# A change to a kernel

A Trainium2 kernel in raw Bass. Each change is traced through the code before it is run; then its result is given, and at the end why.

## The inputs

From the reference program:

~~~python
kernel_name = 'mk_gnn_resnorm_d4_gnn_r8_19ff22'
~~~

The reference program's inputs, by name, type and shape:

~~~text
x: float32 [6250, 128]
src: int32 [206250]
dst: int32 [206250]
edge_attr_128: float32 [206250, 128]
L0_gnn_W1: float32 [256, 512]
L0_gnn_b1: float32 [512]
L0_gnn_W2: float32 [512, 128]
L0_gnn_b2: float32 [128]
L1_gnn_WQ: float32 [128, 128]
L1_gnn_bQ: float32 [128]
L1_gnn_WK: float32 [128, 128]
L1_gnn_bK: float32 [128]
L1_gnn_WV: float32 [128, 128]
L1_gnn_bV: float32 [128]
L1_gnn_WO: float32 [128, 128]
L1_gnn_bO: float32 [128]
L1_gnn_W1: float32 [128, 128]
L1_gnn_b1: float32 [128]
L1_gnn_W2: float32 [128, 128]
L1_gnn_b2: float32 [128]
L1_gnn_ln1_g: float32 [128]
L1_gnn_ln1_b: float32 [128]
L1_gnn_ln2_g: float32 [128]
L1_gnn_ln2_b: float32 [128]
L2_gnn_We1: float32 [256, 128]
L2_gnn_be1: float32 [128]
L2_gnn_We2: float32 [128, 128]
L2_gnn_be2: float32 [128]
L2_gnn_Wn1: float32 [256, 128]
L2_gnn_bn1: float32 [128]
L2_gnn_Wn2: float32 [128, 128]
L2_gnn_bn2: float32 [128]
L3_gnn_W: float32 [128, 128]
L3_gnn_b: float32 [128]
~~~

## The kernel

This version passes the check below. Parts that the changes do not touch are left out, as marked.

~~~python
from contextlib import ExitStack
import concourse.bass as bass
from concourse import mybir
P = 128
D = 128
HEADS = 8
HEAD = D // HEADS
HIDDEN = 512
G = 31
SC = G * P
W = P
U = 1
# ... lines 13 to 32 left out
def gnn_program(nc, xT, edge_attr, src_index, src_id, dst_id, dst_rows, consts,
                w1, w2, wqkv, wo, aw1, aw2, we1, we2, wn1, wn2, w3t, vectors, row_bqkv, row_be1, row_be2, out):
    NODES = xT.shape[1]
    NG = src_id.shape[1] // G
# ... lines 37 to 40 left out
    NB = HI - 3
    SELF = NB
    BUCKETS = NB + 1
    TILES = -(-BUCKETS // 4) * 4
# ... lines 45 to 49 left out
    assert SPR <= P and E >= SC and HI <= P and NG >= 4 and NODES < 2 ** 15 and BUCKETS <= 50
    ctx = ExitStack()
    with ctx:
        def sb(name, shape, dt=F32, scope=ctx):
            return scope.enter_context(nc.sbuf_tensor(name, shape, dt))
        def sem(name):
            return ctx.enter_context(nc.semaphore(name))
# ... lines 57 to 61 left out
        ident = cst[:, 0:P]
        centre_m = cst[:, 2 * P:3 * P]
        iota = cst[:, 3 * P + W:4 * P + W]
# ... lines 65 to 75 left out
        before = sb("before", [G, G], BF16)
# ... lines 77 to 106 left out
        ps = ctx.enter_context(nc.psum_tensor("ps", [P, 8, 512], F32))
# ... lines 108 to 127 left out
        def over_chunks(row, n):
            return row.unsqueeze(1).broadcast_to([P, n, row.shape[1]])
        def over_columns(col, n):
            return col.unsqueeze(2).broadcast_to([P, col.shape[1], n])
# ... lines 132 to 146 left out
        rel = sb("rel", [P, NG, G], scope=sort_scope)
# ... lines 148 to 154 left out
        def targets_of_pass(dve, done, by):
            dve.tensor_scalar(flat(inside), flat(rel), float(P), None, ALU.is_lt).then_inc(moved0, by)
            dve.wait_ge(moved0, done + by)
            dve.scalar_tensor_tensor(flat(inside), flat(rel), 0.0, flat(inside), ALU.is_ge, ALU.mult).then_inc(moved0, by)
# ... lines 159 to 161 left out
            dve.tensor_scalar(flat(dr1), flat(rel), 1.0, None, ALU.add).then_inc(moved0, by)
            dve.wait_ge(moved0, done + MOVE * by)
        with ExitStack() as prep_scope:
# ... lines 165 to 173 left out
            with nc.Block("prepare") as block:
                @block.sync
                def _(sp):
# ... lines 177 to 188 left out
                    sp.dma_start(sort_rel, rel[:, :, :]).then_inc(sort_stored, 16)
# ... lines 190 to 195 left out
                def _(dve):
# ... lines 197 to 210 left out
                    dve.tensor_scalar(iota1[:, :], iota, 1.0, None, ALU.add).then_inc(const_set, 1)
                    dve.tensor_copy(ident_b[:, :], ident).then_inc(const_set, 1)
                    dve.wait_ge(const_set, 14)
                    dve.tensor_scalar(lower[:, :], iota, lane[:, :], None, ALU.is_gt).then_inc(const_set, 1)
                    dve.tensor_scalar(before[:, :], iota[0:G, 0:G], lane[0:G, :], None, ALU.is_gt).then_inc(const_set, 1)
# ... lines 216 to 218 left out
                    dve.tensor_tensor(low_sb[0:SPR, 4:8], low_sb[0:SPR, 4:8], low_sb[0:SPR, 0:4],
                                      ALU.subtract).then_inc(dst_minmax, 1)
                    dve.tensor_copy(src_f[:, :], src_e[:, :]).then_inc(split_ids, 1)
                    dve.tensor_copy(flat(rel), dst_e[:, :]).then_inc(split_ids, 1)
                    dve.tensor_scalar(parts_e, src_e[:, :], 7, None, ALU.arith_shift_right).then_inc(split_ids, 1)
                    dve.wait_ge(split_ids, 3)
                    dve.tensor_tensor(same_e, src_f[:, :], flat(rel), ALU.is_equal).then_inc(split_ids, 1)
                    dve.tensor_copy(flat(bucket0), parts_e).then_inc(split_ids, 1)
                    dve.wait_ge(split_ids, 5)
                    dve.scalar_tensor_tensor(flat(lo1), flat(bucket0), float(-P), src_f[:, :], ALU.mult,
                                             ALU.add).then_inc(range_max, 1)
                    dve.wait_ge(range_max, 1)
                    dve.tensor_scalar(src_f[:, :], flat(bucket0), -1.0, float(SELF), ALU.mult,
                                      ALU.add).then_inc(range_max, 1)
                    dve.wait_ge(range_max, 2)
                    dve.tensor_scalar(flat(lo1), flat(lo1), 1.0, None, ALU.add).then_inc(split_ids, 1)
                    dve.tensor_tensor(src_f[:, :], src_f[:, :], same_e, ALU.mult).then_inc(range_max, 1)
                    dve.wait_ge(range_max, 3)
                    dve.tensor_tensor(flat(bucket0), flat(bucket0), src_f[:, :], ALU.add).then_inc(split_ids, 1)
                    dve.wait_ge(low_ready, 1)
                    dve.tensor_tensor(rel[:, :, :], rel[:, :, :],
                                      ps[:, 2, 0:NG].unsqueeze(2).broadcast_to([P, NG, G]),
                                      ALU.subtract).then_inc(range_max, 1)
                    dve.tensor_copy(base0[:, :], ps[0:1, 0, 0:NG]).then_inc(passes_set, 1)
                    dve.tensor_reduce(small[:, 0:1], ps[0:1, 1, 0:NG], AX.X, ALU.max).then_inc(passes_set, 1)
                    dve.wait_ge(passes_set, 2)
                    dve.tensor_scalar(base[:, :], base0[:, :], float(NODES - W), None, ALU.min).then_inc(passes_set, 1)
                    dve.tensor_copy(small_i[:, 0:1], small[:, 0:1]).then_inc(passes_set, 1)
                    dve.wait_ge(passes_set, 4)
                    dve.tensor_scalar(small_i[:, 1:2], small_i[:, 0:1], 7, None,
                                      ALU.arith_shift_right).then_inc(passes_set, 1)
                    dve.wait_ge(passes_set, 5)
                    dve.tensor_scalar(loops[:, 0:1], small_i[:, 1:2], float(PAIRS), float(PAIRS),
                                      ALU.mult, ALU.add).then_inc(passes_set, 1)
                    dve.tensor_scalar(n_passes[:, 0:1], small_i[:, 1:2], 1.0, None, ALU.add).then_inc(passes_set, 1)
                    dve.wait_ge(range_max, 4)
                    dve.wait_ge(split_ids, 7)
                    targets_of_pass(dve, 0, 1)
                    dve.wait_ge(loaded, 16 * prep_dma)
                    dve.tensor_scalar(wqkv_sb[:, 0:D], wqkv_sb[:, 0:D], HEAD ** -0.5, None, ALU.mult).then_inc(wq_scaled, 1)
                    dve.tensor_scalar(bqkv_sb[:, 0:D], bqkv_sb[:, 0:D], HEAD ** -0.5, None, ALU.mult).then_inc(wq_scaled, 1)
                    dve.wait_ge(biases_spread, 1)
                    dve.tensor_copy(bias_qkv[:, :], ps[:, 3, 0:3 * D]).then_inc(wq_scaled, 1)
                    dve.tensor_copy(bias_ab[:, :], ps[:, 4, 0:2 * D]).then_inc(wq_scaled, 1)
                @block.tensor
                def _(pe):
                    pe.wait_ge(const_set, 16)
                    pe.wait_ge(rows_loaded, 64)
                    pe.wait_ge(dst_minmax, 3)
                    for c in range(4):
                        cols = slice(c * SPR, (c + 1) * SPR)
                        nc.tensor.matmul(ps[0:1, 0, cols], low_sb[0:SPR, c:c + 1], ident[0:SPR, 0:SPR],
                                         start=True, stop=True)
                        nc.tensor.matmul(ps[0:1, 1, cols], low_sb[0:SPR, 4 + c:5 + c], ident[0:SPR, 0:SPR],
                                         start=True, stop=True)
                        last = nc.tensor.matmul(ps[:, 2, cols], low_sb[0:SPR, c:c + 1].broadcast_to([SPR, P]),
                                                ident[0:SPR, 0:SPR], start=True, stop=True)
                    last.then_inc(low_ready, 1)
                    pe.wait_ge(loaded, 16 * prep_dma)
                    pe.wait_ge(wq_scaled, 2)
                    nc.tensor.matmul(ps[:, 3, 0:3 * D], ones[0:1, 0:P], bqkv_sb[:, :], start=True, stop=True)
                    nc.tensor.matmul(ps[:, 4, 0:2 * D], ones[0:1, 0:P], be1_sb[:, :],
                                     start=True, stop=True).then_inc(biases_spread, 1)
        edges_in = [sem(f"edges_in{b}") for b in range(2)]
        hot0 = sem("hot0")
        vals_kept = sem("vals_kept")
        summed0 = sem("summed0")
        added0 = sem("added0")
        bucketed = sem("bucketed")
        totals_ps = sem("totals_ps")
        totals_sb = sem("totals_sb")
        prefixed = sem("prefixed")
        picked = sem("picked")
        ranked = sem("ranked")
        paid = sem("paid")
        coded = sem("coded")
        rank_spread = sem("rank_spread")
        listed = sem("listed")
        turned_ps = sem("turned_ps")
        kept = sem("kept")
# ... lines 299 to 305 stand in the diff
        GP = G + 1
        assert GP == 32 and 8 * BUCKETS <= 512 and 2 * TILES <= P
        def buckets_dve(dve, hot, ids):
            return dve.tensor_tensor(hot[:, 0:G, :], over_chunks(iota1[:, 0:BUCKETS], G), over_columns(ids, BUCKETS),
                                     ALU.is_equal)
        def totals_pe(hot):
            for c in range(G):
                last = nc.tensor.matmul(TOTALS, band[:, G - 1 - c:2 * G - 1 - c], hot[:, c, :],
                                        start=(c == 0), stop=(c == G - 1))
            return last
        def prefix_pe(hot, totals):
            for q in range(4):
                nc.tensor.matmul(PREFIX[:, q, :], lower[:, :], hot[:, 8 * q:8 * q + 8, :].rearrange("p c b -> p (c b)"),
                                 start=True, stop=False, skip_group_check=True)
                for c in range(max(8 * q, 1), min(8 * q + 8, G)):
                    at = (c - 8 * q) * BUCKETS
                    last = nc.tensor.matmul(PREFIX[:, q, at:at + BUCKETS], before[:, c:c + 1].broadcast_to([G, P]),
                                            totals, start=False, stop=(c == min(8 * q + 8, G) - 1),
                                            skip_group_check=True)
            return last
        def pick_dve(dve, chosen, hot):
            return dve.tensor_tensor(chosen[:, :, :].rearrange("p (q c) b -> p q (c b)", q=4), PREFIX,
                                     hot[:, :, :].rearrange("p (q c) b -> p q (c b)", q=4), ALU.mult)
        def codes_pe(rank_hot, pay):
            for c in range(G):
                last = nc.tensor.matmul(CODES, rank_hot[:, c, :], pay[:, c, :, :].rearrange("p w b -> p (w b)"),
                                        start=(c == 0), stop=(c == G - 1))
            return last
        def ranks_dve(dve, chosen, rank):
            return dve.tensor_reduce(rank, chosen[:, :, :], AX.X, ALU.add)
        def rank_hot_dve(dve, rank_hot, rank):
            return dve.tensor_tensor(rank_hot[:, :, :], over_chunks(iota, G), over_columns(rank, P), ALU.is_equal)
        def pay_with(eng, pay, hot, vals):
            for w in range(2):
                last = eng.tensor_tensor(pay[:, :, w, :], hot[:, 0:G, :], over_columns(vals[w], BUCKETS), ALU.mult)
            return last
        with ExitStack() as scope:
            edges = [sb(f"edges{b}", [P, G, D], scope=scope) for b in range(2)]
            dst_hot = [sb(f"dst_hot{b}", [P, G, P], scope=scope) for b in range(2)]
            bucket_hot = [sb(f"bucket_hot{b}", [P, GP, BUCKETS], BF16, scope=scope) for b in range(2)]
            chosen = sb("chosen", [P, GP, BUCKETS], scope=scope)
            rank_all = sb("rank_all", [P, NG, GP], scope=scope)
            rank_hot = sb("rank_hot", [P, G, P], BF16, scope=scope)
            vals = [sb(f"vals{b}", [P, 2, G], BF16, scope=scope) for b in range(2)]
            pay = sb("pay", [P, G, 2, BUCKETS], BF16, scope=scope)
            totals = sb("totals", [G, BUCKETS], BF16, scope=scope)
            list_b = [sb(f"list_b{b}", [P, 2, TILES], BF16, scope=scope) for b in range(2)]
            list_i = [sb(f"list_i{b}", [2 * TILES, P], I16, scope=scope) for b in range(2)]
            rank_max = sb("rank_max", [P, 2], scope=scope)
            row_max = sb("row_max", [1, 8], scope=scope)
            row_i = sb("row_i", [1, 4], I32, scope=scope)
            def of_group(t, g):
                return t[:, ds(g, 1), :].rearrange("p s g -> p (s g)")
            with nc.Block("edge_sums_and_lists") as block:
                @block.sync
                def _(sp):
                    total = passes0(sp)
                    sp.sem_inc(summed0, 2)
                    with sp.Fori(0, total, PAIRS) as first:
                        def load(j, b, at):
                            sp.wait_ge(summed0, j + 1)
                            sp.sem_inc(sp_waited, 1)
                            sp.dma_start(edges[b][:, :, :], edge_attr[at, :].rearrange("(p c) f -> p c f", c=G)
                                         ).then_inc(edges_in[b], 16)
                        with sp.Fori(0, PAIRS - 2) as i:
                            for b in range(2):
                                load((first + i) * 2 + b, b, ds((i * 2 + b) * SC, SC))
                        for g in range(NG - 4, NG):
                            at = min(g * SC, E - SC)
                            load(first * 2 + g, g % 2, slice(at, at + SC))
                @block.gpsimd
                def _(pool):
                    total = passes0(pool)
                    with pool.Fori(0, total) as i:
                        for b in range(2):
                            pool.wait_ge(vals_kept, i * 2 + b + 1)
                            pool.wait_ge(bucketed, i * 2 + b + 1)
                            pool.wait_ge(coded, i * 2 + b + 1)
                            pool.sem_inc(pool_waited, 1)
                            pay_with(pool, pay, bucket_hot[b], [vals[b][:, w, :] for w in range(2)]).then_inc(paid, 1)
                @block.scalar
                def _(act):
                    total = passes0(act)
                    act.sem_inc(totals_sb, 1)
                    act.sem_inc(turned_sb, 1)
                    act.sem_inc(paid, 1)
                    for b in range(2):
                        act.sem_inc(lists_out[b], 16)
                    def vals_step(j, g, b):
                        act.wait_ge(paid, j)
                        act.activation(vals[b][:, 0, :], of_group(dr1, g), ACT.Copy)
                        act.activation(vals[b][:, 1, :], of_group(lo1, g), ACT.Copy).then_inc(vals_kept, 1)
                    def totals_step(j):
                        act.wait_ge(totals_ps, j + 1)
                        act.wait_ge(prefixed, j + 1)
                        act.activation(totals[:, :], TOTALS, ACT.Copy).then_inc(totals_sb, 1)
                    def list_step(j, b):
                        act.wait_ge(coded, j + 2)
                        act.activation(list_b[b][:, :, 0:BUCKETS], CODES.rearrange("p (w t) -> p w t", w=2), ACT.Copy
                                       ).then_inc(listed, 1)
                    def turned_step(j, pair, g, b):
                        act.wait_ge(listed, j + 1)
                        act.activation(slots[:, ds(g, 1), :, :].rearrange("p s w t -> p (s w) t"), list_b[b][:, :, :],
                                       ACT.Copy)
                        act.wait_ge(turned_ps, j + 1)
                        act.wait_ge(lists_out[b], pair * 16 + 16)
                        act.activation(list_i[b][:, :], TURNED, ACT.Copy).then_inc(turned_sb, 1)
                        act.wait_ge(turned_sb, j + 2)
                        act.dma_start(lists[ds(g, 1), :, :].rearrange("s w (t p) -> (s w t) p", p=P), list_i[b][:, :]
                                      ).then_inc(lists_out[b], 16)
                    with act.Fori(0, total, PAIRS) as first:
                        act.wait_ge(moved, first + 1)
                        act.wait_ge(paid, first * 2 + 1)
                        act.activation(vals[0][:, 0, :], of_group(dr1, 0), ACT.Copy)
                        act.activation(vals[0][:, 1, :], of_group(lo1, 0), ACT.Copy).then_inc(vals_kept, 1)
                        totals_step(first * 2)
                        vals_step(first * 2 + 1, 1, 1)
                        totals_step(first * 2 + 1)
                        list_step(first * 2, 0)
                        with act.Fori(0, PAIRS - 1) as i:
                            for d in range(2):
                                g = i * 2 + 1 + d
                                j = first * 2 + g
                                turned_step(j - 1, first + i, g - 1, d)
                                vals_step(j + 1, g + 1, d)
                                totals_step(j + 1)
                                list_step(j, 1 - d)
                        turned_step(first * 2 + NG - 2, first + PAIRS - 1, NG - 2, 0)
                        list_step(first * 2 + NG - 1, 1)
                        turned_step(first * 2 + NG - 1, first + PAIRS - 1, NG - 1, 1)
                    for b in range(2):
                        act.wait_ge(lists_out[b], total * 16 + 16)
                        act.sem_inc(act_waited, 1)
                @block.vector
                def _(dve):
                    total = passes0(dve)
                    dve.sem_inc(added0, 2)
                    dve.sem_inc(ranked, 1)
                    dve.memset(rank_max[:, :], 0.0).then_inc(moved0, 1)
                    for b in range(2):
# ... lines 446 to 458 stand in the diff
                        pick_dve(dve, chosen, bucket_hot[b]).then_inc(picked, 1)
                        dve.wait_ge(picked, j + 1)
                        ranks_dve(dve, chosen, of_group(rank_all, g)).then_inc(ranked, 1)
                        if ahead:
                            bucket_step(j + 1, g + 1, 1 - b)
                        dve.wait_ge(ranked, j + 2)
                        dve.wait_ge(coded, j + 1)
                        rank_hot_dve(dve, rank_hot, rank_all[:, ds(g, 1), 0:G].rearrange("p s g -> p (s g)")
                                     ).then_inc(rank_spread, 1)
                        if ahead:
                            target_step(j + 1, g + 1, 1 - b)
                    def add_step(j, g, b):
                        at = window_start(mybir.EngineType.DVE, g)
                        dve.wait_ge(summed0, j + 3)
                        dve.wait_ge(added0, j + 2)
                        dve.tensor_tensor(acc[:, ds(at, P)], acc[:, ds(at, P)], ps[:, b, 0:P], ALU.add).then_inc(added0, 1)
                    with dve.Fori(0, total, PAIRS) as first:
                        dve.wait_ge(paid, first * 2 + 1)
                        buckets_dve(dve, bucket_hot[0], of_group(bucket, 0)).then_inc(bucketed, 1)
                        target_step(first * 2, 0, 0)
                        rank_step(first * 2, 0, 0, True)
                        add_step(first * 2, 0, 0)
                        with dve.Fori(0, PAIRS - 1) as i:
                            for d in range(2):
                                g = i * 2 + 1 + d
                                j = first * 2 + g
                                rank_step(j, g, 1 - d, True)
                                add_step(j, g, 1 - d)
                        rank_step(first * 2 + NG - 1, NG - 1, 1, False)
                        add_step(first * 2 + NG - 1, NG - 1, 1)
                        dve.wait_ge(paid, first * 2 + NG + 1)
                        dve.tensor_reduce(rank_max[:, 1:2], flat(rank_all), AX.X,
                                          ALU.max).then_inc(range_max, PAIRS)
                        dve.wait_ge(range_max, first * 2 + PAIRS + 4)
                        dve.tensor_tensor(rank_max[:, 0:1], rank_max[:, 0:1], rank_max[:, 1:2],
                                          ALU.max).then_inc(range_max, PAIRS)
                        dve.tensor_scalar(flat(rel), flat(rel), float(W), None, ALU.subtract).then_inc(passes_set, PAIRS)
                        dve.tensor_scalar(base[:, :], base[:, :], float(W), float(NODES - W), ALU.add,
                                          ALU.min).then_inc(passes_set, PAIRS)
                        dve.wait_ge(passes_set, first * 2 + 2 * PAIRS + 7)
                        targets_of_pass(dve, first * MOVE + MOVE + 5, PAIRS)
                        dve.sem_inc(moved, PAIRS)
                @block.tensor
                def _(pe):
# ... lines 503 to 511 stand in the diff
                        pe.wait_ge(hot0, j + 1)
                        pe.wait_ge(added0, j + 1)
                        for c in range(G):
                            last = nc.tensor.matmul(ps[:, b, 0:P], edges[b][:, c, :], dst_hot[b][:, c, :],
                                                    start=(c == 0), stop=(c == G - 1))
                        last.then_inc(summed0, 1)
                    def prefix_step(j, b):
                        pe.wait_ge(totals_sb, j + 2)
                        pe.wait_ge(ranked, j + 1)
                        prefix_pe(bucket_hot[b], totals[:, :]).then_inc(prefixed, 1)
                    def code_step(j):
                        pe.wait_ge(paid, j + 2)
                        pe.wait_ge(rank_spread, j + 1)
                        pe.wait_ge(turned_sb, j + 1)
                        codes_pe(rank_hot, pay).then_inc(coded, 1)
                    def turn_step(j, b):
                        pe.wait_ge(listed, j + 1)
# ... lines 529 to 534 stand in the diff
                        totals_step(first * 2 + 1, 1)
                        prefix_step(first * 2 + 1, 1)
                        code_step(first * 2)
                        with pe.Fori(0, PAIRS - 1) as i:
                            for d in range(2):
                                j = (first + i) * 2 + 1 + d
                                turn_step(j - 1, d)
                                sum_step(j, first + i + d, 1 - d)
                                totals_step(j + 1, d)
                                prefix_step(j + 1, d)
                                code_step(j)
                        last = first * 2 + NG - 1
                        turn_step(last - 1, 0)
                        sum_step(last, first + PAIRS - 1, 1)
                        code_step(last)
                        turn_step(last, 1)
            limits_set = sem("limits_set")
            with nc.Block("rounds") as block:
                @block.tensor
                def _(pe):
                    nc.tensor.matmul(ps[0:1, 0, 0:P], rank_max[:, 0:1], ident, start=True, stop=True).then_inc(limits_set, 1)
                    pe.wait_ge(limits_set, 9)
                    nc.tensor.matmul(ps[:, 1, 0:4], ones[0:1, :], row_max[:, 4:8], start=True, stop=True
                                     ).then_inc(limits_set, 1)
                @block.vector
                def _(dve):
                    dve.wait_ge(limits_set, 1)
                    dve.tensor_reduce(row_max[:, 0:1], ps[0:1, 0, 0:P], AX.X, ALU.max).then_inc(limits_set, 1)
                    dve.wait_ge(limits_set, 2)
                    dve.tensor_copy(row_i[:, 0:1], row_max[:, 0:1]).then_inc(limits_set, 1)
                    dve.wait_ge(limits_set, 3)
                    dve.tensor_scalar(row_i[:, 1:2], row_i[:, 0:1], 7, None, ALU.arith_shift_right).then_inc(limits_set, 1)
                    dve.wait_ge(limits_set, 4)
                    dve.tensor_scalar(row_max[:, 1:2], row_i[:, 1:2], 1.0, None, ALU.add).then_inc(limits_set, 1)
                    dve.wait_ge(limits_set, 5)
                    dve.tensor_tensor(row_max[:, 2:3], row_max[:, 1:2], n_passes[:, 0:1], ALU.mult).then_inc(limits_set, 1)
                    dve.tensor_scalar(row_max[:, 4:5], n_passes[:, 0:1], float(W), None, ALU.mult)
                    dve.tensor_scalar(row_max[:, 5:6], row_max[:, 1:2], float(P), None, ALU.mult)
                    dve.tensor_scalar(row_max[:, 6:7], n_passes[:, 0:1], 1.0, float(W), ALU.subtract, ALU.mult)
                    dve.memset(row_max[:, 7:8], 0.0).then_inc(limits_set, 1)
                    dve.wait_ge(limits_set, 7)
                    dve.tensor_scalar(loops[:, 1:2], row_max[:, 2:3], float(PAIRS), None, ALU.mult)
                    dve.tensor_scalar(row_max[:, 3:4], row_max[:, 2:3], 1.0, float(NG - 1), ALU.is_gt,
                                      ALU.mult).then_inc(limits_set, 1)
                    dve.wait_ge(limits_set, 8)
                    dve.tensor_scalar(loops[:, 2:3], row_max[:, 3:4], 1.0, None, ALU.add).then_inc(limits_set, 1)
                    dve.wait_ge(limits_set, 10)
                    dve.tensor_copy(limits[:, :], ps[:, 1, 0:2])
                    dve.tensor_copy(current[:, :], ps[:, 1, 2:4]).then_inc(limits_set, 1)
                    dve.wait_ge(limits_set, 11)
                    dve.tensor_scalar(base[:, :], base0[:, :], current[0:1, 0:1], float(NODES - W), ALU.add,
                                      ALU.min).then_inc(limits_set, 1)
        sort_scope.close()
        def columns(c):
            return ds(c * T, T)
        def bank(l, b):
            return ps[:, 4 * l + b, :]
        centred_ps = sem("centred_ps")
        squared = sem("squared")
        centred = sem("centred")
        variance_ps = sem("variance_ps")
        std_ready = sem("std_ready")
        inverse_ready = sem("inverse_ready")
        inverse_ps = sem("inverse_ps")
        normed = sem("normed")
        x_kept = sem("x_kept")
        split_step = sem("split_step")
        out_stored = [sem(f"out_stored{l}") for l in range(LANES)]
        def node_tiles(scope, layer):
            tiles = {name: [sb(f"{name}{layer}_{l}", [P, T], scope=scope) for l in range(LANES)]
                     for name in ("tmp", "res", "cen", "sqr", "y", "y2")}
            tiles["std"] = [sb(f"std{layer}_{l}", [P, TJ], scope=scope) for l in range(LANES)]
            tiles["inv"] = [sb(f"inv{layer}_{l}", [P, TJ], scope=scope) for l in range(LANES)]
            return tiles
        def norm_pe(pe, t, nth, ready, count_of):
            for l in range(LANES):
                pe.wait_ge(ready, count_of(l) + 1)
                nc.tensor.matmul(bank(l, 1)[:, 0:T], centre_m, t["res"][l][:, :], start=True, stop=True
                                 ).then_inc(centred_ps, 1)
            for l in range(LANES):
# ... lines 615 to 619 left out
            for l in range(LANES):
                pe.wait_ge(inverse_ready, nth + l + 1)
                for j in range(TJ):
                    last = nc.tensor.matmul(bank(l, 3)[:, j * P:(j + 1) * P],
                                            t["inv"][l][:, j:j + 1].broadcast_to([P, P]), ident, start=True, stop=True)
# ... lines 625 to 663 left out
        def batch_tiles(b):
            return [t for t in range(4 * b, 4 * b + 4) if t < BUCKETS]
        def unit_of(b):
            return min(b // 3, 3)
        def unit_tiles(u):
            return 4 * UNITS[u][0], min(4 * UNITS[u][1], BUCKETS)
        RESORT = 19
        def resort_tiles(raw):
# ... lines 672 to 679 left out
            shared = take(GP * BUCKETS)
            r["chosen"] = shared.rearrange("p (c b) -> p c b", b=BUCKETS)
            r["pay"] = shared[:, 0:G * BUCKETS].bitcast(BF16).rearrange("p (c w b) -> p c w b", w=2, b=BUCKETS)
            r["hot"] = take(GP * BUCKETS // 2).bitcast(BF16).rearrange("p (c b) -> p c b", b=BUCKETS)
            for name in ("rel", "ids", "moved", "below", "inside", "bucket", "dr1"):
# ... lines 685 to 689 left out
            r["totals"] = take(BUCKETS // 2).bitcast(BF16)[0:G, :]
            r["list_i"] = take(P // 2).bitcast(I16)[0:2 * TILES, :]
            return r
        def resort_sp(sp, r, step, came, left, state, first, total):
            sp.wait_ge(state, first * 9 + 9 * PAIRS)
            sp.sem_inc(sp_waited, 1)
            with sp.Fori(0, total) as g:
# ... lines 697 to 699 left out
                sp.dma_start(r["rel"], sort_rel[:, ds(g, 1), :].rearrange("p s c -> p (s c)")).then_inc(came, 16)
# ... lines 701 to 703 left out
        def resort_dve(dve, r, step, came, state, first, total):
# ... lines 705 to 726 left out
            with dve.Fori(0, total) as g:
# ... lines 728 to 732 left out
                dve.tensor_scalar(r["moved"], r["rel"], p, None, ALU.subtract).then_inc(step, 1)
# ... lines 734 to 753 left out
                dve.tensor_copy(r["list_f"][:, :, 0:BUCKETS], CODES.rearrange("p (w t) -> p w t", w=2)).then_inc(step, 1)
                after(RESORT)
                dve.sem_inc(dve_waited, 1)
        def resort_pe(pe, r, step, first, total):
            with pe.Fori(0, total) as g:
# ... lines 759 to 766 left out
                nc.tensor.matmul(TURNED, r["list_f"].rearrange("p w t -> p (w t)"), ident, start=True, stop=True
                                 ).then_inc(step, 1)
                pe.wait_ge(step, s * RESORT + RESORT + 1)
        def resort_act(act, r, step, left, first, total):
            with act.Fori(0, total) as g:
                s = first * 2 + g
                act.wait_ge(step, s * RESORT + 7 + 1)
                act.activation(r["totals"], TOTALS, ACT.Copy).then_inc(step, 1)
# ... lines 775 to 919 left out
        with ExitStack() as scope:
# ... lines 921 to 933 left out
            with nc.Block("layer1_edges") as block:
# ... lines 935 to 953 left out
                def _(dve):
# ... lines 955 to 970 left out
                    def batch(pair, g, n):
# ... lines 972 to 974 left out
                        dve.tensor_tensor(slot_hot[n % 2][:, 0:nt, :], over_chunks(iota1[:, :], nt),
                                          over_columns(slots[:, ds(g, 1), 0, 4 * b:4 * b + nt]
# ... lines 977 to 1076 left out
                def _(pe):
# ... lines 1078 to 1116 left out
                    def group(j, d):
                        pe.wait_ge(group_sb1, j + 1)
                        nc.tensor.matmul(ps[:, 6 + d, 256:256 + P], group_sum[d][:, 0:D], ident, start=True, stop=True
# ... lines 1120 to 1296 left out
        with ExitStack() as scope:
# ... lines 1298 to 1309 left out
            with nc.Block("layer2_edges") as block:
# ... lines 1311 to 1329 left out
                def _(dve):
# ... lines 1331 to 1363 left out
                    def batch(pair, g, n):
# ... lines 1365 to 1367 left out
                        dve.tensor_tensor(slot_hot[n % 2][:, 0:nt, :], over_chunks(iota1[:, :], nt),
                                          over_columns(slots[:, ds(g, 1), 0, 4 * b:4 * b + nt]
# ... lines 1370 to 1433 left out
                def _(pe):
# ... lines 1435 to 1472 left out
                    def group(j, d):
                        pe.wait_ge(group_sb2, j + 1)
                        nc.tensor.matmul(ps[:, 6 + d, 256:256 + P], group_sum[d][:, 0:D], ident, start=True, stop=True)
                        nc.tensor.matmul(ps[0:EXTRA, 6 + d, 384:512], group_sum[d][:, D:D + EXTRA], ident,
# ... lines 1477 to 1509 left out
        with ExitStack() as scope:
# ... lines 1511 to 1519 left out
            with nc.Block("layer2_nodes") as block:
                @block.tensor
                def _(pe):
# ... lines 1523 to 1528 left out
                    with pe.Fori(0, STEPS) as n:
# ... lines 1530 to 1548 left out
                        for l in range(LANES):
                            pe.wait_ge(normed, nth2 + tile(l) + 1)
                            for j in range(TJ):
                                nc.tensor.transpose(bank(l, 2 * j)[:, 0:P], t["y"][l][:, j * P:(j + 1) * P],
                                                    ident).then_inc(y_ps, 1)
# ... lines 1554 to 1642 left out
        with ExitStack() as scope:
            y_window = sb("y_window", [P, max(NG, 40), 3 * D], BF16, scope=scope)
            dst_hot = [sb(f"dst_hot3_{i}", [P, 4, P], BF16, scope=scope) for i in range(2)]
# ... lines 1646 to 1651 left out
            with nc.Block("layer3_edges") as block:
# ... lines 1653 to 1664 left out
                def _(dve):
# ... lines 1666 to 1669 left out
                    def hot(first, quad, i, d):
# ... lines 1671 to 1675 left out
                        dve.tensor_tensor(dst_hot[d][:, 0:nt, :], over_chunks(iota1[:, :], nt), over_columns(number[0], P),
                                          ALU.is_equal)
                        dve.tensor_tensor(src_hot[d][:, 0:nt, :], over_chunks(iota1[:, :], nt), over_columns(number[1], P),
# ... lines 1679 to 1713 left out
                def _(pe):
# ... lines 1715 to 1719 left out
                    def count(first, quad, i, d):
# ... lines 1721 to 1724 left out
                        for j in range(nt):
                            last = nc.tensor.matmul(pairs_ps[d][:, j, :], dst_hot[d][:, j, :], src_hot[d][:, j, :],
# ... lines 1727 to 1769 left out
        with ExitStack() as scope:
            t = node_tiles(scope, 3)
            scales = [sb(f"scales{l}", [P, 2 * TJ], scope=scope) for l in range(LANES)]
            with nc.Block("layer3_nodes") as block:
                @block.tensor
                def _(pe):
                    with pe.Fori(0, STEPS) as n:
                        def tile(l):
                            return n * LANES + l
                        for l in range(LANES):
                            pe.wait_ge(scales3, tile(l) + 1)
                            pe.wait_ge(agg3, tile(l) * AGG + AGG)
                            for j in range(2 * TJ):
                                last = nc.tensor.matmul(bank(l, 0)[:, j * P:(j + 1) * P],
                                                        scales[l][:, j:j + 1].broadcast_to([P, P]), ident,
# ... lines 1785 to 1842 left out
    first = np.arange(scs) * SC
# ... lines 1844 to 1894 left out
~~~

## The check

Each version is built for the chip and then run in the instruction-level simulator with its race detector on. The run must end, and the outputs must be finite and agree with the reference within bounds. A version can fail by a data race, a semaphore race, a deadlock, NaN or inf, wrong values, a read of memory that it has not written, or a refusal by the build. The simulator fills memory that was never written with NaN and refuses most reads of bytes that still belong to an earlier tile.

## Change 1, to the kernel above

~~~diff
--- before.py
+++ after.py
@@ -299,7 +299,9 @@
         turned_sb = sem("turned_sb")
         lists_out = [sem(f"lists_out{b}") for b in range(2)]
         moved = sem("moved")
-        TOTALS = ps[0:G, 2, 0:BUCKETS]
+        iota_set = sem("iota_set")
+        IOTA_PS = ps[:, 2, P:2 * P]
+        TOTALS = ps[0:G, 7, 2 * P:2 * P + BUCKETS]
         PREFIX = ps[:, 3:7, 0:8 * BUCKETS]
         CODES = ps[:, 7, 0:2 * BUCKETS]
         TURNED = ps[0:2 * TILES, 7, P:2 * P]
@@ -446,13 +448,14 @@
                         dve.memset(bucket_hot[b][:, :, :], 0.0).then_inc(moved0, 1)
                         dve.memset(list_b[b][:, :, BUCKETS:TILES], 0.0).then_inc(moved0, 1)
                     dve.wait_ge(moved0, MOVE + 5)
+                    dve.wait_ge(iota_set, 1)
                     dve.sem_inc(moved, 1)
                     def bucket_step(j, g, b):
                         dve.wait_ge(paid, j)
                         buckets_dve(dve, bucket_hot[b], of_group(bucket, g)).then_inc(bucketed, 1)
                     def target_step(j, g, b):
                         dve.wait_ge(summed0, j + 1)
-                        dve.tensor_tensor(dst_hot[b][:, :, :], over_chunks(iota, G), over_columns(of_group(rel, g), P),
+                        dve.tensor_tensor(dst_hot[b][:, :, :], over_chunks(IOTA_PS, G), over_columns(of_group(rel, g), P),
                                           ALU.is_equal).then_inc(hot0, 1)
                     def rank_step(j, g, b, ahead):
                         dve.wait_ge(prefixed, j + 2)
@@ -503,9 +506,11 @@
                     total = passes0(pe)
                     pe.sem_inc(prefixed, 1)
                     pe.sem_inc(coded, 1)
+                    nc.tensor.matmul(IOTA_PS, ident, iota, start=True, stop=True).then_inc(iota_set, 1)
                     def totals_step(j, b):
                         pe.wait_ge(bucketed, j + 1)
                         pe.wait_ge(totals_sb, j + 1)
+                        pe.wait_ge(turned_sb, j)
                         totals_pe(bucket_hot[b]).then_inc(totals_ps, 1)
                     def sum_step(j, pair, b):
                         pe.wait_ge(edges_in[b], pair * 16 + 16)
@@ -529,6 +534,7 @@
                         nc.tensor.matmul(TURNED, list_b[b][:, :, :].rearrange("p w t -> p (w t)"), ident_b[:, :],
                                          start=True, stop=True).then_inc(turned_ps, 1)
                     with pe.Fori(0, total, PAIRS) as first:
+                        pe.wait_ge(turned_sb, first * 2 + 1)
                         totals_step(first * 2, 0)
                         prefix_step(first * 2, 0)
                         sum_step(first * 2, first, 0)
~~~

### Trace

1. Hunks in order.
   - Names: adds semaphore `iota_set`, `IOTA_PS` (bank 2, columns 128..255, 128 partitions), and moves `TOTALS` from bank 2 to bank 7, columns 256..256+BUCKETS, partitions 0..30.
   - DVE start: `dve.wait_ge(iota_set, 1)`.
   - `target_step`: in0 becomes `IOTA_PS`.
   - PE start: a matmul writes `IOTA_PS`; `totals_step` gains `pe.wait_ge(turned_sb, j)`.
   - PE outer loop: `pe.wait_ge(turned_sb, first * 2 + 1)`.

2. Shapes. BUCKETS is at most 50, so TOTALS ends by column 306 of 512. CODES takes columns 0..99 at most and TURNED 128..255, so bytes are disjoint, though all three share bank 7. PREFIX is banks 3..6, sums are banks 0 and 1. Bank 2 is left to `IOTA_PS` alone in this block.

3. Is the iota matmul legal and right? The moving operand is 128 by 128, one bank, `start=True, stop=True`. With `ident` stationary the result is `iota` itself, integers 0..127 times 1.0 plus zeros, so equality with `rel` is kept. Both operands are slices of `cst`, which the prepare block already used.

4. Can DVE take it? `tensor_tensor` has one PSUM input, `IOTA_PS`, and one SBUF input, `rel`. The Trainium skill's PSUM page permits at most one PSUM tensor input on VectorE. `over_chunks` uses `unsqueeze(1).broadcast_to`, the kind of view already taken of `ps[:, 2, 0:NG]`. The partition dimension is untouched.

5. Is `IOTA_PS` written before its first read, and never beside one? The matmul increments `iota_set` on completion; DVE waits for 1 before any `target_step`. Nothing in the PE loops writes bank 2 again. The early matmul follows prepare's DVE reads of bank 2 across the Block boundary; DVE there also waits `range_max` 4 after that read. "rounds" likewise opens with an unwaited bank 0 matmul after `add_step` reads bank 0, and the Block end orders these.

6. Bank 7, first trips. ACT starts `turned_sb` at 1. With first=0, the outer wait wants 1; `totals_step(0)` wants 0. TOTALS(0) is written, then `prefix_step(0)` waits `totals_sb` 2, which needs ACT's read of TOTALS(0). `totals_step(1)` wants `turned_sb` 1 and `totals_sb` 2; prefix(1) wants 3. Only then does `code_step(0)` write CODES. Thus no PE write meets an ACT read of TOTALS.

7. CODES(0): ACT reads after `coded` 2. PE's next bank 7 writer is `turn_step(0)`, waiting `listed` 1, incremented by that very read. Between them is no other bank 7 matmul.

8. TURNED(0): PE goes on to sum(1) in bank 1, then `totals_step(2)`. Could this write bank 7 while ACT reads TURNED(0)? The new wait wants `turned_sb` 2, reached by the TURNED(0) activation. Generally, totals(j+1) wants j+1, meaning turned steps 0..j-1 have finished; the latest turn issued is j-1. The collision is shut out.

9. Last trip and next pass. `turn_step(last)` is followed by the next pass's totals. There first*2 equals NG, and the added `turned_sb >= first * 2 + 1` equals 1 plus NG reads. The inner wait alone would be one short; the outer line supplies it. totals(NG+1) wants NG+1, already held.

10. Deadlock? totals(j+1) needs turned(j-1), which needs turn(j-1), issued earlier on PE, `listed` j and the earlier list store. ACT performs `turned_step(j-1)` before `totals_step(j+1)`, so no cycle appears. DVE's startup wait depends on PE's preamble, which waits on nothing from DVE in the printed lines.

11. Written bits. A `start=True` clears the whole bank's bits in its quadrants. The totals and codes chains each run all 31 matmuls unbroken on the in-order PE, so neither clears the other midway. Each result is read before the next start, by steps 6 to 9.

12. Resort also uses TOTALS. PE ends each trip with `pe.wait_ge(step, s * RESORT + RESORT + 1)`, so the next totals follows the trip's chain. Layers 1 and 2 use bank 7 columns 256..383 for group sums; the lines ordering their last reads against resort are left out. The printed `resort_sp` begins after `state` covers the previous round.

13. Semaphore races: `turned_sb` is incremented only by ACT in order; `iota_set` has one increment. Neither admits ambiguity.

14. Weighing: the riskiest access is the totals write into bank 7 beside ACT's TURNED read, closed by `pe.wait_ge(turned_sb, j)` and the outer wait. The resort remains the unseen residue. A pass is expected.

Verdict before the run: it passes the check (chance of passing: 86 in 100).

### Result

The version passed the check.

## Why change 1 passed

A near version failed with a data race:

~~~text
PsumBankConflict: PSUM bank conflict (core 0): PE WRITE(ps) and the earlier DVE READ(ps) both use PSUM bank 2, partitions 0-31, and nothing orders them: the earlier instruction is DVE instruction #52 and engine PE is only synchronized with DVE instructions through #51.
Prior Instruction I-507 : DVE TensorTensor wait:S[summed0]>=R[DVE_tmp_502] out=[dt.float32@dst_hot0_set:[[3968, 128], [1, 3968]]] in=[dt.float32@ps_set+1152:[[4096, 128], [0, 31], [1, 128]], dt.float32@rel_set:[[1612, 128], [1, 31], [0, 128]]] op=AluOpType.is_equal  update:S[hot0]++1
[cut]
~~~

From that version to this one:

~~~diff
--- before.py
+++ after.py
@@ -302,5 +302,5 @@
         iota_set = sem("iota_set")
         IOTA_PS = ps[:, 2, P:2 * P]
-        TOTALS = ps[0:G, 2, 0:BUCKETS]
+        TOTALS = ps[0:G, 7, 2 * P:2 * P + BUCKETS]
         PREFIX = ps[:, 3:7, 0:8 * BUCKETS]
         CODES = ps[:, 7, 0:2 * BUCKETS]
@@ -511,4 +511,5 @@
                         pe.wait_ge(bucketed, j + 1)
                         pe.wait_ge(totals_sb, j + 1)
+                        pe.wait_ge(turned_sb, j)
                         totals_pe(bucket_hot[b]).then_inc(totals_ps, 1)
                     def sum_step(j, pair, b):
@@ -534,4 +535,5 @@
                                          start=True, stop=True).then_inc(turned_ps, 1)
                     with pe.Fori(0, total, PAIRS) as first:
+                        pe.wait_ge(turned_sb, first * 2 + 1)
                         totals_step(first * 2, 0)
                         prefix_step(first * 2, 0)
~~~

The rule, in both the Trainium skill's PSUM page and the message, guards PSUM by bank and 32-partition quadrant, so disjoint columns do not separate two engines.

The near version kept TOTALS in bank 2 beside `IOTA_PS`. Its message names I-507, the DVE read at `ps_set+1152`, which is 2 × 512 + 128, and a PE write that the printed part does not identify. After the early matmul, PE writes bank 2 in this block only in totals, so the writer is a totals matmul, likely that of `totals_step(first * 2, 0)`: `buckets_dve` is followed directly by `target_step` on DVE, and the only DVE semaphore that totals waits for is `bucketed`. That fits PE being synchronized through #51 but not #52.

`TOTALS = ps[0:G, 7, 2 * P:2 * P + BUCKETS]` leaves bank 2 in this block with one early PE write, ordered by `iota_set`.

The danger moves to bank 7, where ACT reads TURNED. `pe.wait_ge(turned_sb, j)` makes totals(j+1) wait for j+1, meaning turned reads 0 to j-1 are done. The inner wait before a second pass would ask only NG, so `pe.wait_ge(turned_sb, first * 2 + 1)` asks NG+1 and covers the last read. CODES is covered by `listed`, and TOTALS by `totals_sb` before the next code step. The move without these waits is not run.

The trace in hindsight. The forecast was right. Step 8 decided it, with step 9 for the pass boundary and steps 6 and 7 for the other bank 7 reads. Step 5 gave the near version's point in another form: no PE loop write is left in bank 2.



Step 12 rested on left-out lines for the order between the group sums and the resort, and step 5 leaned on the Block boundary for prepare's bank 2 read. The pass shows that the simulator found no conflict at either place; it settles nothing about the chip.

To carry over. When a constant operand moves into PSUM, check every other engine's reads and writes in that bank and quadrant, whatever their columns; when a tensor is moved out to another bank, trace its waits against each access there by another engine, including across the outer loop's boundary.
